# A change to a kernel

A Trainium2 kernel in Tile for eight cores. Each change is traced through the code before it is run; then its result is given, and at the end why.

## The inputs

From the reference program:

~~~python
kernel_name = 'mk_perceiver_d1_seqx_r4_ec94cd'
~~~

The reference program's inputs, by name, type and shape, before any split over the cores:

~~~text
x: bfloat16 [4, 64, 256]
ctx_1024: bfloat16 [4, 1024, 256]
L0_xattn_Wq: bfloat16 [256, 1024]
L0_xattn_Wk: bfloat16 [256, 1024]
L0_xattn_Wv: bfloat16 [256, 1024]
L0_xattn_Wo: bfloat16 [1024, 256]
L0_xattn_bo: bfloat16 [256]
L0_attn_Wq: bfloat16 [256, 256]
L0_attn_Wk: bfloat16 [256, 256]
L0_attn_Wv: bfloat16 [256, 256]
L0_attn_rel_bias_table: bfloat16 [1023, 16]
L0_attn_ln_gamma: bfloat16 [256]
L0_attn_ln_beta: bfloat16 [256]
L0_ffn_Wq: bfloat16 [16, 256, 16]
L0_ffn_Wk: bfloat16 [16, 256, 16]
L0_ffn_Wv: bfloat16 [16, 256, 16]
L0_ffn_gate_W: bfloat16 [256, 8]
L0_ffn_W1: bfloat16 [8, 256, 1024]
L0_ffn_b1: bfloat16 [8, 1024]
L0_ffn_W2: bfloat16 [8, 1024, 256]
L0_ffn_b2: bfloat16 [8, 256]
L0_ffn_ln1_g: bfloat16 [256]
L0_ffn_ln1_b: bfloat16 [256]
L0_ffn_ln2_g: bfloat16 [256]
L0_ffn_ln2_b: bfloat16 [256]
~~~

## The kernel

This version passes the check below.

~~~python
from contextlib import ExitStack
from concourse import mybir
import concourse.bass as bass
from concourse.replica_groups import get_cc_xor_peer_info
BF = mybir.dt.bfloat16
F = mybir.dt.float32
FR = mybir.dt.float32r
ACT = mybir.ActivationFunctionType
OP = mybir.AluOpType
AX = mybir.AxisListType
ET = mybir.EngineType
GROUPS = [list(range(8))]
def input_shard_spec():
    ab = ("core_a", "core_b")
    return {
        "x": (ab, None, None),
        "ctx_1024": (ab, None, None),
        "L0_xattn_Wq": (None, "hbm"),
        "L0_xattn_Wk": (None, "hbm"),
        "L0_xattn_Wv": (None, "hbm"),
        "L0_xattn_Wo": ("hbm", None),
    }
def kernel(tc, ins, outs):
    nc = tc.nc
    V, S, G, T = nc.vector, nc.scalar, nc.gpsimd, nc.tensor
    S.preload_act_table_set("natural_log_exp_and_others")
    with tc.sbuf_pool(name="w", bufs=1) as wp, tc.sbuf_pool(name="a", bufs=1) as ap_, tc.sbuf_pool(name="r", bufs=2) as rp, \
            tc.manual_schedule(engines={ET.PE, ET.Activation, ET.DVE, ET.SP}), ExitStack() as stack:
        def wt(shape, dt, name):
            return wp.tile(shape, dt, name=name)
        def at(shape, dt, name):
            return ap_.tile(shape, dt, name=name)
        def rt(shape, dt, name):
            return rp.tile(shape, dt, name=name)
        peer = at([64, 256], F, "peer")
        ev3 = at([32, 8, 256], BF, "ev3")
        cc = stack.enter_context(tc.collective(replica_groups=GROUPS, shared_outs=[peer[:], ev3[:]], sems=2))
        ld = nc.sync.dma_start
        x_sb = wt([64, 256], BF, "x_sb")
        ld(x_sb[:], ins["x"][0])
        wk = wt([128, 2, 512], BF, "wk")
        ld(wk[:], ins["L0_xattn_Wk"].rearrange("(k p) f -> p k f", p=128))
        wq = wt([128, 2, 512], BF, "wq")
        ld(wq[:], ins["L0_xattn_Wq"].rearrange("(k p) f -> p k f", p=128))
        cv = ins["ctx_1024"][0].rearrange("(t p) d -> p t d", p=128)
        ctx = []
        for q in range(2):
            c_ = wt([128, 4, 256], BF, f"ctx{q}")
            ld(c_[:], cv[:, 4 * q:4 * q + 4])
            ctx.append(c_)
        wv = wt([128, 2, 512], BF, "wv")
        ld(wv[:], ins["L0_xattn_Wv"].rearrange("(k p) f -> p k f", p=128))
        wo = wt([128, 4, 256], BF, "wo")
        ld(wo[:], ins["L0_xattn_Wo"].rearrange("(k p) f -> p k f", p=128))
        def bcast_row(name, nm, n=64):
            t = wt([n, 256], BF, nm)
            ld(t[:], bass.AP(tensor=ins[name], offset=0, ap=[[0, n], [1, 256]]))
            return t
        bo = bcast_row("L0_xattn_bo", "bo")
        waT = []
        for nm in ("q", "k", "v"):
            t = wt([128, 2, 256], BF, "wa" + nm)
            ld(t[:], ins["L0_attn_W" + nm].rearrange("(k p) f -> p k f", p=128))
            waT.append(t)
        brow = wt([64, 64, 16], BF, "brow")
        ld(brow[:].rearrange("p i h -> p (i h)"), bass.AP(tensor=ins["L0_attn_rel_bias_table"], offset=0, ap=[[16, 64], [1, 1024]]))
        ag, ab = bcast_row("L0_attn_ln_gamma", "ag"), bcast_row("L0_attn_ln_beta", "ab")
        wf = []
        for nm in ("q", "k", "v"):
            t = wt([128, 2, 16, 16], BF, "wf" + nm)
            for k in range(2):
                ld(t[:, k], ins["L0_ffn_W" + nm][:, k * 128:(k + 1) * 128, :].rearrange("h p f -> p h f"))
            wf.append(t)
        onesb = wt([128, 512], BF, "onesb")
        V.memset(onesb[:], 1.0)
        ones = wt([128, 128], F, "ones")
        V.memset(ones[:], 1.0)
        eps = wt([128, 1], F, "eps")
        V.memset(eps[:], 1e-5)
        zf = wt([128, 288], F, "zf")
        V.memset(zf[:], 0.0)
        idb = wt([128, 128], BF, "idb")
        G.affine_select(out=idb[:], in_=onesb[:, 0:128], pattern=[[-1, 128]], compare_op=OP.is_equal, fill=0.0, base=0, channel_multiplier=1)
        pv = nc.vector.partition_id()
        par = pv % 2
        ps_ = nc.scalar.partition_id()
        spar = ps_ % 2
        def stats(src, bn=None):
            n = src.shape[0]
            if bn is None:
                bn = rt([64, 6], F, "bn")
                V.bn_stats(bn[0:n], src)
            mv = rt([64, 2], F, "mv")
            V.bn_aggr(mv[0:n], bn[0:n])
            lv = rt([64, 1], F, "lv")
            S.activation(lv[0:n], mv[0:n, 1:2], ACT.Ln, bias=eps[0:n], scale=1.0)
            rs = rt([64, 1], F, "rs")
            S.activation(rs[0:n], lv[0:n], ACT.Exp, scale=-0.5)
            return mv[0:n, 0:1], rs[0:n]
        part = at([64, 256], F, "part")
        xb = at([64, 256], F, "xb")
        QT = [at([128, 2, 128], BF, f"QT{t}") for t in range(4)]
        ctxT = [[at([128, 512], BF, f"ctxT{q}{k}") for k in range(2)] for q in range(2)]
        with tc.psum_pool(name="psU", bufs=8) as pU:
            def ut(shape, dt=F):
                return pU.tile(shape, dt, name="u")
            scr = ut([128, 512])
            def warm(n, w=512):
                for i in range(n):
                    T.matmul(scr[:, 0:w], onesb[:, 0:128], onesb[:, 0:w], start=True, stop=True)
            warm(6)
            wkp = [ut([128, 2, 256], BF) for h in range(2)]
            def wk_tr(h):
                for c in range(2):
                    for k in range(2):
                        T.transpose(wkp[h][:, c, k * 128:(k + 1) * 128], wk[:, k, (2 * h + c) * 128:(2 * h + c + 1) * 128], idb[:])
            wk_tr(0)
            mu, rs = stats(x_sb[:])
            xn = at([64, 256], BF, "xn")
            V.tensor_scalar(xn[:], x_sb[:], mu, rs, op0=OP.subtract, op1=OP.mult)
            xnp = ut([128, 2, 64], BF)
            for k in range(2):
                T.transpose(xnp[:, k], xn[:, k * 128:(k + 1) * 128], idb[0:64, 0:64])
            wk_tr(1)
            wkT = [at([128, 2, 256], BF, f"wkT{h}") for h in range(2)]
            S.copy(wkT[0][:], wkp[0][:])
            xnT = at([128, 2, 64], BF, "xnT")
            V.tensor_copy(xnT[:], xnp[:])
            V.tensor_copy(wkT[1][:], wkp[1][:])
            qp = ut([128, 4, 64])
            for c in range(4):
                for k in range(2):
                    T.matmul(qp[:, c], wq[:, k, c * 128:(c + 1) * 128], xnT[:, k], start=(k == 0), stop=(k == 1))
            qT = at([128, 4, 64], BF, "qT")
            S.activation(qT[:], qp[:], ACT.Copy, scale=0.125)
            warm(1)
            Qp = [ut([128, 2, 2, 2, 64]) for pr in range(2)]
            ctp = {}
            def qk(t):
                pr, h = t // 2, t % 2
                for c in range(2):
                    for k in range(2):
                        T.matmul(Qp[pr][:, h, k, c], wkT[h][64 * pr:64 * pr + 64, c, k * 128:(k + 1) * 128], qT[64 * pr:64 * pr + 64, 2 * h + c], start=True, stop=True)
            def qev(t, eng):
                eng(QT[t][:], Qp[t // 2][:, t % 2].rearrange("p k c i -> p k (c i)"))
            def ctx_tr(q, k):
                ctp[q, k] = ut([128, 4, 128], BF)
                for t in range(4):
                    T.transpose(ctp[q, k][:, t], ctx[q][:, t, k * 128:(k + 1) * 128], idb[:])
            def ctx_ev(q, k, eng):
                eng(ctxT[q][k][:], ctp[q, k][:].rearrange("p a b -> p (a b)"))
            qk(0)
            qk(1)
            ctx_tr(0, 0)
            ctx_tr(0, 1)
            qk(2)
            qk(3)
            ctx_tr(1, 0)
            ctx_tr(1, 1)
            qev(0, V.tensor_copy)
            ctx_ev(0, 0, V.tensor_copy)
            ctx_ev(0, 1, S.copy)
            ctx_ev(1, 0, V.tensor_copy)
            qev(1, S.copy)
            ctx_ev(1, 1, S.copy)
            qev(2, V.tensor_copy)
            qev(3, V.tensor_copy)
        with tc.psum_pool(name="psT", bufs=2) as pT, tc.psum_pool(name="psM", bufs=1) as pM, tc.psum_pool(name="psS", bufs=2) as pS:
            sps, P, sm, Pn, PTp, PT = {}, {}, {}, {}, {}, {}
            def sim(t, q):
                if q == 0:
                    sps[t] = pS.tile([128, 1024], F, name="s")
                for k in range(2):
                    T.matmul(sps[t][:, q * 512:(q + 1) * 512], QT[t][:, k], ctxT[q][k][:], start=(k == 0), stop=(k == 1))
            def mxe(t):
                nm = rt([128, 1], F, "nm")
                V.tensor_reduce(nm[:], sps[t][:], axis=AX.X, op=OP.max, negate=True)
                P[t] = rt([128, 1024], BF, "P")
                sm[t] = rt([128, 1], F, "sm")
                S.activation(P[t][:], sps[t][:], ACT.Exp, bias=nm[:], scale=1.0, accum_out=sm[t][:])
            def norm(t):
                ri = rt([128, 1], F, "ri")
                V.reciprocal(ri[:], sm[t][:])
                Pn[t] = rt([128, 1024], BF, "Pn")
                V.tensor_scalar(Pn[t][:], P[t][:], ri[:], None, op0=OP.mult)
            def tr(t):
                PTp[t] = [pT.tile([128, 4, 128], BF, name="t") for q in range(2)]
                for j in range(8):
                    T.transpose(PTp[t][j // 4][:, j % 4], Pn[t][:, j * 128:(j + 1) * 128], idb[:])
                PT[t] = [rt([128, 4, 128], BF, f"PT{q}") for q in range(2)]
            def pev(t, q):
                (S.copy if q else V.tensor_copy)(PT[t][q][:], PTp[t][q][:])
            ZT = [at([128, 2, 128], BF, f"ZT{t}") for t in range(3)]
            zps = {}
            def zmm(t):
                zps[t] = pM.tile([128, 2, 128], F, name=f"m{t % 2}")
                for j in range(8):
                    for k in range(2):
                        T.matmul(zps[t][:, k], ctx[j // 4][:, j % 4, k * 128:(k + 1) * 128], PT[t][j // 4][:, j % 4], start=(j == 0 and k == 0), stop=(j == 7), skip_group_check=True)
            oT = [at([128, 2, 64], BF, f"oT{h}") for h in range(2)]
            ops = {}
            def out(pr, h, z):
                for c in range(2):
                    hd = 2 * (2 * h + c) + pr
                    for k in range(2):
                        T.matmul(ops[0][64 * pr:64 * pr + 64, h, c], wv[:, k, hd * 64:(hd + 1) * 64], z(k)[:, c * 64:c * 64 + 64], start=(k == 0), stop=(k == 1))
            sim(0, 0)
            sim(0, 1)
            sim(1, 0)
            sim(1, 1)
            mxe(0)
            mxe(1)
            norm(0)
            tr(0)
            sim(2, 0)
            sim(2, 1)
            norm(1)
            pev(0, 0)
            pev(0, 1)
            tr(1)
            sim(3, 0)
            sim(3, 1)
            mxe(2)
            pev(1, 0)
            pev(1, 1)
            zmm(0)
            mxe(3)
            S.copy(ZT[0][:], zps[0][:])
            norm(2)
            zmm(1)
            tr(2)
            norm(3)
            pev(2, 0)
            pev(2, 1)
            tr(3)
            S.copy(ZT[1][:], zps[1][:])
            zmm(2)
            pev(3, 0)
            pev(3, 1)
            ops[0] = pS.tile([128, 2, 2, 64], F, name="s")
            z3 = [pM.tile([128, 128], F, name="m1"), pS.tile([128, 128], F, name="s")]
            ZT3 = [at([128, 128], BF, f"ZT3{k}") for k in range(2)]
            for k in range(2):
                for j in range(8):
                    T.matmul(z3[k][:], ctx[j // 4][:, j % 4, k * 128:(k + 1) * 128], PT[3][j // 4][:, j % 4], start=(j == 0), stop=(j == 7))
                if k == 0:
                    S.copy(ZT[2][:], zps[2][:])
                    out(0, 0, lambda k: ZT[0][:, k])
                    out(0, 1, lambda k: ZT[1][:, k])
                    out(1, 0, lambda k: ZT[2][:, k])
                    S.copy(ZT3[0][:], z3[0][:])
            V.tensor_copy(ZT3[1][:], z3[1][:])
            S.copy(oT[0][:], ops[0][:, 0])
            S.copy(oT[1][0:64], ops[0][0:64, 1])
            out(1, 1, lambda k: ZT3[k][:])
            yp = pM.tile([64, 256], F, name="m0")
            for c in range(2):
                T.matmul(yp[:], oT[0][:, c], wo[:, c], start=(c == 0), stop=False)
            V.tensor_copy(oT[1][64:128], ops[0][64:128, 1])
            for c in range(2):
                T.matmul(yp[:], oT[1][:, c], wo[:, 2 + c], start=False, stop=(c == 1))
            G.tensor_tensor(xb[:], x_sb[:], bo[:], op=OP.add)
            G.tensor_scalar(xb[:], xb[:], 0.5, None, op0=OP.mult)
            V.tensor_tensor(part[:], yp[:], xb[:], op=OP.add)
        for arm in tc.SwitchCoreId([ET.Pool]):
            p = get_cc_xor_peer_info(arm.logical, 1, node_id_4=arm.node_id_4)
            cc.remote_dma(peer[:], part[:], remote_sem=cc.sems[0], pid=p.peer_pid, routing_id=p.peer_routing_id, dma_engine_mask=p.peer_dma_mask)
        cc.wait_inc(cc.sems[0], 16, acquire=[peer[:]])
        W1 = [wt([128, 2, 1024], BF, f"W1_{e}") for e in range(8)]
        W2 = [wt([128, 8, 256], BF, f"W2_{e}") for e in range(8)]
        def ldW1(e):
            ld(W1[e][:], ins["L0_ffn_W1"][e].rearrange("(k p) f -> p k f", p=128))
        def ldW2(e):
            ld(W2[e][:], ins["L0_ffn_W2"][e].rearrange("(k p) f -> p k f", p=128))
        gate = wt([128, 2, 8], BF, "gate")
        ld(gate[:], ins["L0_ffn_gate_W"].rearrange("(k p) e -> p k e", p=128))
        g1, b1r = bcast_row("L0_ffn_ln1_g", "g1", 32), bcast_row("L0_ffn_ln1_b", "b1r", 32)
        g2, b2r = bcast_row("L0_ffn_ln2_g", "g2", 32), bcast_row("L0_ffn_ln2_b", "b2r", 32)
        eb1 = wt([16, 4, 128], BF, "eb1")
        ld(eb1[:], ins["L0_ffn_b1"].rearrange("(a b) (t p) -> (b t) a p", b=2, p=128))
        eb2 = wt([8, 256], BF, "eb2")
        ld(eb2[:], ins["L0_ffn_b2"][:, :])
        for e in range(2):
            ldW1(e)
        gdum = wt([1, 4], F, "gdum")
        ld(gdum[:], part[0:1, 0:4])
        for e in range(2, 8):
            ldW1(e)
        for e in range(8):
            ldW2(e)
        def asel(out, in_, pattern, base, cm, op=OP.is_equal, fill=0.0):
            G.affine_select(out=out, in_=in_, pattern=pattern, compare_op=op, fill=fill, base=base, channel_multiplier=cm)
        idf = wt([128, 128], F, "idf")
        asel(idf[:], ones[:], [[-1, 128]], 0, 1)
        idr = wt([128, 128], FR, "idr")
        G.tensor_copy(idr[:], idf[:])
        m4 = wt([128, 4], F, "m4")
        G.memset(m4[:], 0.0)
        for b in range(2):
            asel(m4[64 * b:64 * b + 64], ones[64 * b:64 * b + 64, 0:4], [[-16, 4]], 0, 1, op=OP.is_ge)
            asel(m4[64 * b:64 * b + 64], m4[64 * b:64 * b + 64], [[16, 4]], 15, -1, op=OP.is_ge)
        qzB, qzC, vblks = [], [], []
        for e in range(2):
            t = wt([128, 2, 64], FR, f"qzB{e}")
            G.tensor_copy(t[:].rearrange("p a b -> p (a b)"), zf[:, 0:128])
            qzB.append(t)
            t = wt([128, 4, 32], FR, f"qzC{e}")
            G.tensor_copy(t[:].rearrange("p a b -> p (a b)"), zf[:, 0:128])
            qzC.append(t)
        for st_ in range(2):
            vb = wt([128, 8, 2, 18], FR, f"vblk{st_}")
            G.tensor_copy(vb[:].rearrange("p a b c -> p (a b c)"), zf[:])
            for b in range(2):
                G.tensor_copy(vb[64 * b:64 * b + 64, :, b, 16:18], ones[64 * b:64 * b + 64, 0:16].rearrange("p (a b) -> p a b", a=8))
            vblks.append(vb)
        Bfr = wt([128, 8, 64], FR, "Bfr")
        arev = wt([64, 2, 64], BF, "arev")
        asel(arev[:], onesb[0:64, 0:128].rearrange("p (a b) -> p a b", a=2), [[0, 2], [1, 64]], -63, 1)
        WF = [t[:].rearrange("p k h f -> p k (h f)") for t in wf]
        negm2 = wt([128, 96], BF, "negm2")
        G.memset(negm2[:], 0.0)
        for b in range(4):
            asel(negm2[32 * b:32 * b + 32], negm2[32 * b:32 * b + 32], [[-1, 96]], 32, 1, op=OP.is_ge, fill=-1e30)
        sel16 = wt([16, 16, 32], BF, "sel16")
        asel(sel16[:], onesb[0:16].rearrange("p (a b) -> p a b", a=16), [[-1, 16], [0, 32]], 0, 1)
        sel2 = wt([8, 8, 32], BF, "sel2")
        asel(sel2[:], onesb[0:8, 0:256].rearrange("p (a b) -> p a b", a=8), [[-1, 8], [0, 32]], 0, 1)
        istk = wt([128, 32], FR, "istk")
        bm = wt([128, 4], F, "bm")
        for b in range(4):
            asel(istk[32 * b:32 * b + 32], ones[32 * b:32 * b + 32, 0:32], [[-1, 32]], 0, 1)
        asel(bm[:], ones[:, 0:4], [[-32, 4]], 0, 1, op=OP.is_ge)
        asel(bm[:], bm[:], [[32, 4]], 31, -1, op=OP.is_ge)
        with tc.psum_pool(name="psB", bufs=7) as pB, tc.psum_pool(name="psW", bufs=1) as pW:
            def pt(shape, dt=F):
                return pB.tile(shape, dt, name="b")
            scr = pW.tile([128, 512], F, name="scr")
            def warm(n, w=512):
                for i in range(n):
                    T.matmul(scr[:, 0:w], onesb[:, 0:128], onesb[:, 0:w], start=True, stop=True)
            WA = []
            for i, t in enumerate(waT):
                ps = pt([128, 2, 256], BF)
                for k in range(2):
                    for e in range(2):
                        T.transpose(ps[:, k, e * 128:(e + 1) * 128], t[:, e, k * 128:(k + 1) * 128], idb[:])
                w = wt([128, 2, 256], BF, f"WA{i}")
                S.copy(w[:], ps[:])
                WA.append(w[:])
            for q in range(2):
                ps = pt([128, 32, 16])
                T.matmul(ps[:].rearrange("p i h -> p (i h)"), arev[:].rearrange("p a b -> p (a b)"), brow[:, 32 * q:32 * q + 32].rearrange("p i h -> p (i h)"), start=True, stop=True)
                for b in range(2):
                    (S.copy if q else V.tensor_copy)(Bfr[64 * b:64 * b + 64, :, 32 * q:32 * q + 32], ps[64 * b:64 * b + 64].rearrange("p i (a b) -> p a b i", b=2)[:, :, b])
            warm(6)
            x1 = at([64, 256], F, "x1")
            V.tensor_tensor(x1[:], part[:], peer[:], op=OP.add)
            def project(src, W, qz, own, vblk):
                ps = pt([128, 2, 64], FR)
                for k in range(2):
                    T.transpose(ps[:, k], src[:, k * 128:(k + 1) * 128], idr[0:64, 0:64])
                xh = rt([128, 2, 64], BF, "xh")
                V.tensor_copy(xh[:], ps[:])
                xl = rt([128, 2, 64], BF, "xl")
                V.tensor_tensor(xl[:], ps[:], xh[:], op=OP.subtract)
                kq = [[pt([128, 64]) for w in range(2)] for e in range(2)]
                for x_ in (xh, xl):
                    for e in range(2):
                        for w in (1, 0):
                            for k in range(2):
                                T.matmul(kq[e][w][:], W[w][:, k, e * 128:(e + 1) * 128], x_[:, k], start=(k == 0 and x_ is xh), stop=(k == 1 and x_ is xl))
                kxs = []
                for e in range(2):
                    kx = rt([128, 4, 64], FR, f"kx{e}")
                    V.tensor_tensor(kx[:], kq[e][1][:].unsqueeze(1).broadcast_to([128, 4, 64]), m4[:].unsqueeze(2).broadcast_to([128, 4, 64]), op=OP.mult)
                    kxs.append(kx)
                    for s in range(2):
                        if own:
                            S.copy(qz[e][64 * s:64 * s + 64, 2 * e + s], kq[e][0][64 * s:64 * s + 64, bass.ds(32 * spar, 32)])
                        else:
                            S.copy(qz[e][64 * s:64 * s + 64, s], kq[e][0][64 * s:64 * s + 64])
                vp = pt([128, 256])
                for x_ in (xh, xl):
                    for k in range(2):
                        for b in range(2):
                            T.matmul(vp[64 * b:64 * b + 64], x_[:, k], W[2][:, k], start=(k == 0 and x_ is xh), stop=(k == 1 and x_ is xl))
                vv = vp[:].rearrange("p (a b f) -> p a b f", a=8, b=2)
                for b in range(2):
                    S.copy(vblk[64 * b:64 * b + 64, :, b, 0:16], vv[64 * b:64 * b + 64, :, b, :])
                return kxs
            def softmax_un(sp, n):
                m = rt([128, n], F, "mx")
                V.tensor_reduce(m[:], sp[:], axis=AX.X, op=OP.max)
                sc = rt([128, n, 64], F, "sc")
                V.tensor_tensor(sc[:], sp[:], m[:].unsqueeze(2).broadcast_to([128, n, 64]), op=OP.subtract)
                pe = rt([128, n * 64], FR, "pe")
                S.activation(pe[:], sc[:].rearrange("p a b -> p (a b)"), ACT.Exp, scale=0.0625)
                return pe
            def ln_apply(os_, n, gam, res, out, bn=None):
                mu, rs = stats(os_, bn)
                tmp = rt([64, 256], F, "lt")
                V.scalar_tensor_tensor(tmp[0:n], os_, mu, gam, op0=OP.subtract, op1=OP.mult)
                V.scalar_tensor_tensor(out, tmp[0:n], rs, res, op0=OP.mult, op1=OP.add)
            mu, rs = stats(x1[:])
            xn1 = at([64, 256], FR, "xn1")
            V.tensor_scalar(xn1[:], x1[:], mu, rs, op0=OP.subtract, op1=OP.mult)
            negm = wt([128, 64], BF, "negm")
            selp = wt([64, 32], FR, "selp")
            V.tensor_copy(negm[:], negm2[:, bass.ds(32 - 32 * par, 64)])
            V.tensor_copy(selp[:], idf[0:64, bass.ds(32 * par, 32)])
            x1b = at([64, 256], F, "x1b")
            G.tensor_tensor(x1b[:], x1[:], ab[:], op=OP.add)
            vblk = vblks[0]
            kxs = project(xn1, WA, qzB, False, vblk)
            sp = []
            for e in range(2):
                p = pt([128, 4, 64])
                T.matmul(p[:].rearrange("p a b -> p (a b)"), qzB[e][:].rearrange("p a b -> p (a b)"), kxs[e][:].rearrange("p a b -> p (a b)"), start=True, stop=True)
                sp.append(p)
            ob = pt([64, 8, 2, 18])
            for a in range(8):
                T.matmul(ob[:, a].rearrange("p b f -> p (b f)"), Bfr[:, a], vblk[:, a].rearrange("p b f -> p (b f)"), start=True, stop=True)
            obs = at([64, 16, 16], F, "obs")
            pes = []
            for e in range(2):
                pes.append(softmax_un(sp[e], 4))
                if e == 0:
                    S.copy(obs[:], ob[:].rearrange("p a b f -> p (a b) f")[:, :, 0:16])
            os_ = at([64, 256], F, "osB")
            os3 = os_[:].rearrange("p (a b) -> p a b", a=16)
            bn2 = at([64, 2, 6], F, "bn2")
            for e in range(2):
                tp = pt([128, 2, 128], FR)
                for c in range(2):
                    T.transpose(tp[:, c], pes[e][:, c * 128:(c + 1) * 128], idr[:])
                pT_ = rt([128, 2, 128], FR, "pT")
                (V.tensor_copy if e == 0 else S.copy)(pT_[:], tp[:])
                o = pt([64, 4, 2, 18])
                for s in range(2):
                    for c in range(2):
                        a = 2 * s + c
                        T.matmul(o[:, a].rearrange("p b f -> p (b f)"), pT_[:, c, s * 64:(s + 1) * 64], vblk[:, 4 * e + a].rearrange("p b f -> p (b f)"), start=True, stop=True)
                o16 = o[:].rearrange("p a b f -> p (a b) f")
                oh = os3[:, 8 * e:8 * e + 8]
                ri = rt([64, 8], F, "riB")
                V.reciprocal(ri[:], o16[:, :, 16])
                V.tensor_tensor(oh, o16[:, :, 0:16], ri[:].unsqueeze(2).broadcast_to([64, 8, 16]), op=OP.mult)
                V.tensor_tensor(oh, oh, obs[:, 8 * e:8 * e + 8], op=OP.add)
                V.bn_stats(bn2[:, e], os_[:, 128 * e:128 * e + 128])
            x2 = at([64, 256], F, "x2")
            ln_apply(os_[:], 64, ag[:], x1b[:], x2[:], bn2)
            mu, rs = stats(x2[:])
            xr = [at([64, 256], FR, f"xr{i}") for i in range(2)]
            n2 = xr[1]
            V.tensor_scalar(n2[:], x2[:], mu, rs, op0=OP.subtract, op1=OP.mult)
            G.tensor_copy(xr[0][:], x2[:])
        with tc.psum_pool(name="psC", bufs=4) as pB, tc.psum_pool(name="psH", bufs=1) as pH:
            def pt(shape, dt=F):
                return pB.tile(shape, dt, name="b")
            hps = [pH.tile([128, 2, 8, 32], F, name=f"h{i}") for i in range(4)]
            for i in range(4):
                T.matmul(hps[i][:].rearrange("p a b c -> p (a b c)"), eb1[:, i], sel16[:].rearrange("p a b -> p (a b)"), start=True, stop=False, skip_group_check=True)
            vblk = vblks[1]
            kxs = project(n2, WF, qzC, True, vblk)
            sp = pt([128, 4, 64])
            spf = sp[:].rearrange("p a b -> p (a b)")
            T.matmul(sp[:], idb[:], negm[:].unsqueeze(1).broadcast_to([128, 4, 64]), start=True, stop=False)
            for e in range(2):
                T.matmul(spf, qzC[e][:].rearrange("p a b -> p (a b)"), kxs[e][:].rearrange("p a b -> p (a b)"), start=False, stop=(e == 1))
            own = pt([32, 2, 256])
            for i in range(2):
                T.matmul(own[:, i], selp[:], xr[i][:], start=True, stop=True)
            pe = softmax_un(sp, 4)
            owns = at([32, 2, 256], F, "owns")
            S.copy(owns[:], own[:])
            n2b = at([32, 256], F, "n2b")
            G.tensor_tensor(n2b[:], owns[:, 1], b1r[:], op=OP.add)
            xb2 = at([32, 256], F, "xb2")
            G.tensor_tensor(xb2[:], owns[:, 0], b2r[:], op=OP.add)
            o = pt([32, 8, 2, 18])
            tp = [pt([128, 128], FR) for c in range(2)]
            for c in range(2):
                T.transpose(tp[c][:], pe[:, c * 128:(c + 1) * 128], idr[:])
            pTs = [rt([128, 128], FR, f"pTc{c}") for c in range(2)]
            V.tensor_copy(pTs[0][:], tp[0][:])
            S.copy(pTs[1][:], tp[1][:])
            for c in range(2):
                for es in range(4):
                    a = 2 * es + c
                    T.matmul(o[:, a].rearrange("p b f -> p (b f)"), pTs[c][:, es * 32:(es + 1) * 32], vblk[:, a].rearrange("p b f -> p (b f)"), start=True, stop=True)
            o16 = o[:].rearrange("p a b f -> p (a b) f")
            ri = at([32, 16], F, "riC")
            V.reciprocal(ri[:], o16[:, :, 16])
            os_ = at([32, 256], F, "osC")
            V.tensor_tensor(os_[:].rearrange("p (a b) -> p a b", a=16), o16[:, :, 0:16], ri[:].unsqueeze(2).broadcast_to([32, 16, 16]), op=OP.mult)
            y = at([32, 256], F, "y")
            ln_apply(os_[:], 32, g1[:], n2b[:], y[:])
            xy = at([32, 256], F, "xy")
            G.tensor_tensor(xy[:], xb2[:], y[:], op=OP.add)
            yps = pt([128, 2, 32])
            for k in range(2):
                T.transpose(yps[:, k], y[:, k * 128:(k + 1) * 128], idf[0:32, 0:32])
            yT = at([128, 2, 4, 32], BF, "yT")
            V.tensor_copy(yT[:], yps[:].unsqueeze(2).broadcast_to([128, 2, 4, 32]))
            yTl = at([128, 2, 4, 32], BF, "yTl")
            V.tensor_tensor(yTl[:], yps[:].unsqueeze(2).broadcast_to([128, 2, 4, 32]), yT[:], op=OP.subtract)
            o2 = [pt([128, 256]) for g in range(2)]
            def gemm1(e):
                for t in range(8):
                    for k in range(2):
                        T.matmul(hps[e // 2][:, e % 2, t], W1[e][:, k, t * 128:(t + 1) * 128], yT[:, k, 0], start=False, stop=(k == 1 and t == 7 and e % 2 == 1), skip_group_check=True)
            hs = [at([128, 2, 8, 32], BF, f"hs{i}") for i in range(4)]
            def relu(i):
                if i % 2 == 0:
                    S.activation(hs[i][:], hps[i][:], ACT.Relu)
                else:
                    V.tensor_scalar(hs[i][:], hps[i][:], 0.0, None, op0=OP.max)
            def gemm2(g):
                for t in range(8):
                    for c in range(4):
                        e = 4 * g + c
                        T.matmul(o2[g][32 * c:32 * c + 32], hs[e // 2][:, e % 2, t], W2[e][:, t], start=False, stop=(t == 7), skip_group_check=True)
            for g in range(2):
                T.matmul(o2[g][:], sel2[:, 4 * g:4 * g + 4].rearrange("p a b -> p (a b)"), eb2[:], start=True, stop=False, skip_group_check=True)
            gemm1(0)
            lg = pt([128, 8])
            for y_ in (yT, yTl):
                for k in range(2):
                    T.matmul(lg[:], y_[:, k].rearrange("p a b -> p (a b)"), gate[:, k], start=(k == 0 and y_ is yT), stop=(k == 1 and y_ is yTl))
            for e in range(1, 8):
                gemm1(e)
            m8 = at([128, 8], F, "m8")
            ls = at([128, 8], F, "ls")
            V.tensor_copy(ls[:], lg[:])
            V.max(m8[:], ls[:])
            nm1 = at([128, 1], F, "nm1")
            V.tensor_scalar(nm1[:], m8[:, 0:1], -1.0, None, op0=OP.mult)
            ex = at([128, 8], F, "ex")
            S.activation(ex[:], ls[:], ACT.Exp, bias=nm1[:], scale=1.0)
            relu(0)
            wx = at([128, 2, 4], F, "wx")
            den = at([128, 1], F, "den")
            V.scalar_tensor_tensor(wx[:].rearrange("p a b -> p (a b)"), ls[:], m8[:, 1:2], ex[:], op0=OP.is_ge, op1=OP.mult, accum_out=den[:])
            relu(1)
            gemm2(0)
            rd = at([128, 1], F, "rd")
            V.reciprocal(rd[:], den[:])
            wm = at([128, 2, 4], F, "wm")
            V.tensor_tensor(wm[:], wx[:], bm[:].unsqueeze(1).broadcast_to([128, 2, 4]), op=OP.mult)
            wr = at([128, 2], F, "wr")
            V.tensor_reduce(wr[:], wm[:], axis=AX.X, op=OP.add)
            w2 = at([128, 2], F, "w2")
            V.tensor_scalar(w2[:], wr[:], rd[:], None, op0=OP.mult)
            relu(2)
            relu(3)
            gemm2(1)
            os2 = [at([128, 256], FR, f"os2{g}") for g in range(2)]
            S.activation(os2[0][:], o2[0][:], ACT.Identity, scale=w2[:, 0:1])
            V.tensor_scalar(os2[1][:], o2[1][:], w2[:, 1:2], None, op0=OP.mult)
            fp = pt([32, 256])
            for g in range(2):
                T.matmul(fp[:], istk[:], os2[g][:], start=(g == 0), stop=(g == 1))
            fo = at([32, 256], BF, "fo")
            ln_apply(fp[:], 32, g2[:], xy[:], fo[:])
            inc = cc.remote_dma_broadcast_einops(ev3[:], fo[:], remote_sem=cc.sems[1], repeat="R p f -> S p R f")
            cc.wait_inc(cc.sems[1], inc, acquire=[ev3[:]])
            ld(outs[0].rearrange("b (u t) d -> t b u d", u=2), ev3[:].rearrange("p (b u) f -> p b u f", u=2))
~~~

## The check

Each version is built for the chip and then run in the instruction-level simulator with its race detector on. The run must end, and the outputs must be finite and agree with the reference within bounds. A version can fail by a data race, a semaphore race, a deadlock, NaN or inf, wrong values, a read of memory that it has not written, or a refusal by the build. The simulator fills memory that was never written with NaN and refuses most reads of bytes that still belong to an earlier tile. Tile gives a tile its slot at its first write; tiles of one tag take their slots in the order in which the code first writes them, while other ready work may be reordered; a deadlock over slots is found when the kernel is built. The race detector takes semaphore waits and drains, with what follows from them, as order. Queue order serves between TensorE's matmuls and transposes, except in the row-tile case below; on another engine it does not order a compute instruction's write after an earlier compute instruction's read, whatever the distance. It also counts as data races, when nothing orders them, two engines on one PSUM bank and 32-partition quadrant, reads included; two matmuls from different row tiles of one tiling mode into one bank and quadrant; and two Pool instructions in which different Q7 cores both read or both write the same 16 partitions, the cores being counted from each operand's start partition. A wait on an engine's compute instruction covers its earlier compute instructions. Most reads of SBUF or PSUM bytes last written under another tensor's name are refused, padding included.

## Change 1, to the kernel above

~~~diff
--- before.py
+++ after.py
@@ -101,10 +101,12 @@
         xb = at([64, 256], F, "xb")
         QT = [at([128, 2, 128], BF, f"QT{t}") for t in range(4)]
         ctxT = [[at([128, 512], BF, f"ctxT{q}{k}") for k in range(2)] for q in range(2)]
-        with tc.psum_pool(name="psU", bufs=8) as pU:
+        with tc.psum_pool(name="psS", bufs=2) as pS:
+          with tc.psum_pool(name="psU", bufs=4) as pU:
             def ut(shape, dt=F):
                 return pU.tile(shape, dt, name="u")
-            scr = ut([128, 512])
+            scr = pS.tile([128, 1024], F, name="s")
+            Qp = pS.tile([128, 2, 2, 2, 2, 64], F, name="s")
             def warm(n, w=512):
                 for i in range(n):
                     T.matmul(scr[:, 0:w], onesb[:, 0:128], onesb[:, 0:w], start=True, stop=True)
@@ -133,39 +135,35 @@
                     T.matmul(qp[:, c], wq[:, k, c * 128:(c + 1) * 128], xnT[:, k], start=(k == 0), stop=(k == 1))
             qT = at([128, 4, 64], BF, "qT")
             S.activation(qT[:], qp[:], ACT.Copy, scale=0.125)
-            warm(1)
-            Qp = [ut([128, 2, 2, 2, 64]) for pr in range(2)]
             ctp = {}
             def qk(t):
                 pr, h = t // 2, t % 2
                 for c in range(2):
                     for k in range(2):
-                        T.matmul(Qp[pr][:, h, k, c], wkT[h][64 * pr:64 * pr + 64, c, k * 128:(k + 1) * 128], qT[64 * pr:64 * pr + 64, 2 * h + c], start=True, stop=True)
+                        T.matmul(Qp[:, pr, h, k, c], wkT[h][64 * pr:64 * pr + 64, c, k * 128:(k + 1) * 128], qT[64 * pr:64 * pr + 64, 2 * h + c], start=True, stop=True)
             def qev(t, eng):
-                eng(QT[t][:], Qp[t // 2][:, t % 2].rearrange("p k c i -> p k (c i)"))
+                eng(QT[t][:], Qp[:, t // 2, t % 2].rearrange("p k c i -> p k (c i)"))
             def ctx_tr(q, k):
                 ctp[q, k] = ut([128, 4, 128], BF)
                 for t in range(4):
                     T.transpose(ctp[q, k][:, t], ctx[q][:, t, k * 128:(k + 1) * 128], idb[:])
             def ctx_ev(q, k, eng):
                 eng(ctxT[q][k][:], ctp[q, k][:].rearrange("p a b -> p (a b)"))
-            qk(0)
-            qk(1)
             ctx_tr(0, 0)
+            for t in range(4):
+                qk(t)
             ctx_tr(0, 1)
-            qk(2)
-            qk(3)
             ctx_tr(1, 0)
             ctx_tr(1, 1)
             qev(0, V.tensor_copy)
             ctx_ev(0, 0, V.tensor_copy)
             ctx_ev(0, 1, S.copy)
             ctx_ev(1, 0, V.tensor_copy)
-            qev(1, S.copy)
             ctx_ev(1, 1, S.copy)
             qev(2, V.tensor_copy)
             qev(3, V.tensor_copy)
-        with tc.psum_pool(name="psT", bufs=2) as pT, tc.psum_pool(name="psM", bufs=1) as pM, tc.psum_pool(name="psS", bufs=2) as pS:
+            qev(1, S.copy)
+          with tc.psum_pool(name="psT", bufs=2) as pT, tc.psum_pool(name="psM", bufs=1) as pM:
             sps, P, sm, Pn, PTp, PT = {}, {}, {}, {}, {}, {}
             def sim(t, q):
                 if q == 0:
@@ -174,7 +172,13 @@
                     T.matmul(sps[t][:, q * 512:(q + 1) * 512], QT[t][:, k], ctxT[q][k][:], start=(k == 0), stop=(k == 1))
             def mxe(t):
                 nm = rt([128, 1], F, "nm")
-                V.tensor_reduce(nm[:], sps[t][:], axis=AX.X, op=OP.max, negate=True)
+                if t == 0:
+                    nm2 = rt([128, 2], F, "nm2")
+                    for q in range(2):
+                        V.tensor_reduce(nm2[:, q:q + 1], sps[t][:, q * 512:(q + 1) * 512], axis=AX.X, op=OP.max, negate=True)
+                    V.tensor_tensor(nm[:], nm2[:, 0:1], nm2[:, 1:2], op=OP.min)
+                else:
+                    V.tensor_reduce(nm[:], sps[t][:], axis=AX.X, op=OP.max, negate=True)
                 P[t] = rt([128, 1024], BF, "P")
                 sm[t] = rt([128, 1], F, "sm")
                 S.activation(P[t][:], sps[t][:], ACT.Exp, bias=nm[:], scale=1.0, accum_out=sm[t][:])
@@ -208,6 +212,18 @@
             sim(0, 1)
             sim(1, 0)
             sim(1, 1)
+            WAps, WA = {}, {}
+            def wa_tr(i, pool, name):
+                WAps[i] = pool.tile([128, 2, 256], BF, name=name)
+                for k in range(2):
+                    for e in range(2):
+                        T.transpose(WAps[i][:, k, e * 128:(e + 1) * 128], waT[i][:, e, k * 128:(k + 1) * 128], idb[:])
+            def wa_ev(i):
+                w = wt([128, 2, 256], BF, f"WA{i}")
+                S.copy(w[:], WAps[i][:])
+                WA[i] = w[:]
+            wa_tr(0, pM, "m0")
+            wa_tr(1, pM, "m1")
             mxe(0)
             mxe(1)
             norm(0)
@@ -218,6 +234,8 @@
             pev(0, 0)
             pev(0, 1)
             tr(1)
+            wa_ev(0)
+            wa_ev(1)
             sim(3, 0)
             sim(3, 1)
             mxe(2)
@@ -331,28 +349,25 @@
             asel(istk[32 * b:32 * b + 32], ones[32 * b:32 * b + 32, 0:32], [[-1, 32]], 0, 1)
         asel(bm[:], ones[:, 0:4], [[-32, 4]], 0, 1, op=OP.is_ge)
         asel(bm[:], bm[:], [[32, 4]], 31, -1, op=OP.is_ge)
-        with tc.psum_pool(name="psB", bufs=7) as pB, tc.psum_pool(name="psW", bufs=1) as pW:
+        pW = stack.enter_context(tc.psum_pool(name="psW", bufs=1))
+        with tc.psum_pool(name="psB", bufs=7) as pB:
             def pt(shape, dt=F):
                 return pB.tile(shape, dt, name="b")
             scr = pW.tile([128, 512], F, name="scr")
             def warm(n, w=512):
                 for i in range(n):
                     T.matmul(scr[:, 0:w], onesb[:, 0:128], onesb[:, 0:w], start=True, stop=True)
-            WA = []
-            for i, t in enumerate(waT):
-                ps = pt([128, 2, 256], BF)
-                for k in range(2):
-                    for e in range(2):
-                        T.transpose(ps[:, k, e * 128:(e + 1) * 128], t[:, e, k * 128:(k + 1) * 128], idb[:])
-                w = wt([128, 2, 256], BF, f"WA{i}")
-                S.copy(w[:], ps[:])
-                WA.append(w[:])
+            wa_tr(2, pB, "b")
+            wa_ev(2)
+            Bps = []
             for q in range(2):
                 ps = pt([128, 32, 16])
                 T.matmul(ps[:].rearrange("p i h -> p (i h)"), arev[:].rearrange("p a b -> p (a b)"), brow[:, 32 * q:32 * q + 32].rearrange("p i h -> p (i h)"), start=True, stop=True)
+                Bps.append(ps)
+            warm(8)
+            def b_ev(q):
                 for b in range(2):
-                    (S.copy if q else V.tensor_copy)(Bfr[64 * b:64 * b + 64, :, 32 * q:32 * q + 32], ps[64 * b:64 * b + 64].rearrange("p i (a b) -> p a b i", b=2)[:, :, b])
-            warm(6)
+                    S.copy(Bfr[64 * b:64 * b + 64, :, 32 * q:32 * q + 32], Bps[q][64 * b:64 * b + 64].rearrange("p i (a b) -> p a b i", b=2)[:, :, b])
             x1 = at([64, 256], F, "x1")
             V.tensor_tensor(x1[:], part[:], peer[:], op=OP.add)
             def project(src, W, qz, own, vblk):
@@ -363,16 +378,17 @@
                 V.tensor_copy(xh[:], ps[:])
                 xl = rt([128, 2, 64], BF, "xl")
                 V.tensor_tensor(xl[:], ps[:], xh[:], op=OP.subtract)
-                kq = [[pt([128, 64]) for w in range(2)] for e in range(2)]
+                kqt = [pt([128, 2, 64]) for w in range(2)]
+                kq = [[kqt[w][:, e] for w in range(2)] for e in range(2)]
                 for x_ in (xh, xl):
-                    for e in range(2):
-                        for w in (1, 0):
+                    for w in (1, 0):
+                        for e in range(2):
                             for k in range(2):
-                                T.matmul(kq[e][w][:], W[w][:, k, e * 128:(e + 1) * 128], x_[:, k], start=(k == 0 and x_ is xh), stop=(k == 1 and x_ is xl))
+                                T.matmul(kq[e][w], W[w][:, k, e * 128:(e + 1) * 128], x_[:, k], start=(k == 0 and e == 0 and x_ is xh), stop=(k == 1 and x_ is xl), skip_group_check=True)
                 kxs = []
                 for e in range(2):
                     kx = rt([128, 4, 64], FR, f"kx{e}")
-                    V.tensor_tensor(kx[:], kq[e][1][:].unsqueeze(1).broadcast_to([128, 4, 64]), m4[:].unsqueeze(2).broadcast_to([128, 4, 64]), op=OP.mult)
+                    V.tensor_tensor(kx[:], kq[e][1].unsqueeze(1).broadcast_to([128, 4, 64]), m4[:].unsqueeze(2).broadcast_to([128, 4, 64]), op=OP.mult)
                     kxs.append(kx)
                     for s in range(2):
                         if own:
@@ -380,21 +396,22 @@
                         else:
                             S.copy(qz[e][64 * s:64 * s + 64, s], kq[e][0][64 * s:64 * s + 64])
                 vp = pt([128, 256])
-                for x_ in (xh, xl):
+                def vmm(lo):
+                    x_ = xl if lo else xh
                     for k in range(2):
                         for b in range(2):
-                            T.matmul(vp[64 * b:64 * b + 64], x_[:, k], W[2][:, k], start=(k == 0 and x_ is xh), stop=(k == 1 and x_ is xl))
-                vv = vp[:].rearrange("p (a b f) -> p a b f", a=8, b=2)
-                for b in range(2):
-                    S.copy(vblk[64 * b:64 * b + 64, :, b, 0:16], vv[64 * b:64 * b + 64, :, b, :])
-                return kxs
+                            T.matmul(vp[64 * b:64 * b + 64], x_[:, k], W[2][:, k], start=(k == 0 and not lo), stop=(k == 1 and lo), skip_group_check=True)
+                def vev():
+                    vv = vp[:].rearrange("p (a b f) -> p a b f", a=8, b=2)
+                    for b in range(2):
+                        S.copy(vblk[64 * b:64 * b + 64, :, b, 0:16], vv[64 * b:64 * b + 64, :, b, :])
+                return kxs, vmm, vev
             def softmax_un(sp, n):
-                m = rt([128, n], F, "mx")
-                V.tensor_reduce(m[:], sp[:], axis=AX.X, op=OP.max)
-                sc = rt([128, n, 64], F, "sc")
-                V.tensor_tensor(sc[:], sp[:], m[:].unsqueeze(2).broadcast_to([128, n, 64]), op=OP.subtract)
+                m = rt([128, n], FR, "mx")
+                V.tensor_reduce(m[:], sp[:], axis=AX.X, op=OP.max, negate=True)
+                T.matmul(sp[:], idr[:], m[:].unsqueeze(2).broadcast_to([128, n, 64]), start=False, stop=True, skip_group_check=True)
                 pe = rt([128, n * 64], FR, "pe")
-                S.activation(pe[:], sc[:].rearrange("p a b -> p (a b)"), ACT.Exp, scale=0.0625)
+                S.activation(pe[:], sp[:].rearrange("p a b -> p (a b)"), ACT.Exp, scale=0.0625)
                 return pe
             def ln_apply(os_, n, gam, res, out, bn=None):
                 mu, rs = stats(os_, bn)
@@ -402,6 +419,8 @@
                 V.scalar_tensor_tensor(tmp[0:n], os_, mu, gam, op0=OP.subtract, op1=OP.mult)
                 V.scalar_tensor_tensor(out, tmp[0:n], rs, res, op0=OP.mult, op1=OP.add)
             mu, rs = stats(x1[:])
+            b_ev(0)
+            b_ev(1)
             xn1 = at([64, 256], FR, "xn1")
             V.tensor_scalar(xn1[:], x1[:], mu, rs, op0=OP.subtract, op1=OP.mult)
             negm = wt([128, 64], BF, "negm")
@@ -411,21 +430,21 @@
             x1b = at([64, 256], F, "x1b")
             G.tensor_tensor(x1b[:], x1[:], ab[:], op=OP.add)
             vblk = vblks[0]
-            kxs = project(xn1, WA, qzB, False, vblk)
+            kxs, vmm, vev = project(xn1, WA, qzB, False, vblk)
+            vmm(False)
             sp = []
             for e in range(2):
                 p = pt([128, 4, 64])
-                T.matmul(p[:].rearrange("p a b -> p (a b)"), qzB[e][:].rearrange("p a b -> p (a b)"), kxs[e][:].rearrange("p a b -> p (a b)"), start=True, stop=True)
+                T.matmul(p[:].rearrange("p a b -> p (a b)"), qzB[e][:].rearrange("p a b -> p (a b)"), kxs[e][:].rearrange("p a b -> p (a b)"), start=True, stop=True, skip_group_check=True)
                 sp.append(p)
+            vmm(True)
+            vev()
+            pes = [softmax_un(sp[e], 4) for e in range(2)]
             ob = pt([64, 8, 2, 18])
             for a in range(8):
                 T.matmul(ob[:, a].rearrange("p b f -> p (b f)"), Bfr[:, a], vblk[:, a].rearrange("p b f -> p (b f)"), start=True, stop=True)
             obs = at([64, 16, 16], F, "obs")
-            pes = []
-            for e in range(2):
-                pes.append(softmax_un(sp[e], 4))
-                if e == 0:
-                    S.copy(obs[:], ob[:].rearrange("p a b f -> p (a b) f")[:, :, 0:16])
+            S.copy(obs[:], ob[:].rearrange("p a b f -> p (a b) f")[:, :, 0:16])
             os_ = at([64, 256], F, "osB")
             os3 = os_[:].rearrange("p (a b) -> p a b", a=16)
             bn2 = at([64, 2, 6], F, "bn2")
@@ -454,23 +473,29 @@
             n2 = xr[1]
             V.tensor_scalar(n2[:], x2[:], mu, rs, op0=OP.subtract, op1=OP.mult)
             G.tensor_copy(xr[0][:], x2[:])
-        with tc.psum_pool(name="psC", bufs=4) as pB, tc.psum_pool(name="psH", bufs=1) as pH:
+        with tc.psum_pool(name="psC", bufs=5) as pB, tc.psum_pool(name="psH", bufs=1) as pH:
             def pt(shape, dt=F):
                 return pB.tile(shape, dt, name="b")
-            hps = [pH.tile([128, 2, 8, 32], F, name=f"h{i}") for i in range(4)]
-            for i in range(4):
+            hps = [pH.tile([128, 2, 8, 32], F, name=f"h{i}") for i in range(2)]
+            def hbias(i):
                 T.matmul(hps[i][:].rearrange("p a b c -> p (a b c)"), eb1[:, i], sel16[:].rearrange("p a b -> p (a b)"), start=True, stop=False, skip_group_check=True)
+            hbias(0)
+            hbias(1)
             vblk = vblks[1]
-            kxs = project(n2, WF, qzC, True, vblk)
             sp = pt([128, 4, 64])
             spf = sp[:].rearrange("p a b -> p (a b)")
             T.matmul(sp[:], idb[:], negm[:].unsqueeze(1).broadcast_to([128, 4, 64]), start=True, stop=False)
+            warm(5)
+            kxs, vmm, vev = project(n2, WF, qzC, True, vblk)
+            vmm(False)
             for e in range(2):
                 T.matmul(spf, qzC[e][:].rearrange("p a b -> p (a b)"), kxs[e][:].rearrange("p a b -> p (a b)"), start=False, stop=(e == 1))
+            vmm(True)
+            vev()
+            pe = softmax_un(sp, 4)
             own = pt([32, 2, 256])
             for i in range(2):
                 T.matmul(own[:, i], selp[:], xr[i][:], start=True, stop=True)
-            pe = softmax_un(sp, 4)
             owns = at([32, 2, 256], F, "owns")
             S.copy(owns[:], own[:])
             n2b = at([32, 256], F, "n2b")
@@ -497,18 +522,26 @@
             ln_apply(os_[:], 32, g1[:], n2b[:], y[:])
             xy = at([32, 256], F, "xy")
             G.tensor_tensor(xy[:], xb2[:], y[:], op=OP.add)
+            o2 = [pt([128, 256]) for g in range(2)]
+            for g in range(2):
+                T.matmul(o2[g][:], sel2[:, 4 * g:4 * g + 4].rearrange("p a b -> p (a b)"), eb2[:], start=True, stop=False, skip_group_check=True)
+            hps += [pt([128, 2, 8, 32]) for i in range(2)]
+            hbias(2)
+            hbias(3)
+            warm(4)
             yps = pt([128, 2, 32])
             for k in range(2):
                 T.transpose(yps[:, k], y[:, k * 128:(k + 1) * 128], idf[0:32, 0:32])
+            yT0 = at([128, 2, 32], BF, "yT0")
+            V.tensor_copy(yT0[:], yps[:])
             yT = at([128, 2, 4, 32], BF, "yT")
-            V.tensor_copy(yT[:], yps[:].unsqueeze(2).broadcast_to([128, 2, 4, 32]))
+            V.tensor_copy(yT[:], yT0[:].unsqueeze(2).broadcast_to([128, 2, 4, 32]))
             yTl = at([128, 2, 4, 32], BF, "yTl")
             V.tensor_tensor(yTl[:], yps[:].unsqueeze(2).broadcast_to([128, 2, 4, 32]), yT[:], op=OP.subtract)
-            o2 = [pt([128, 256]) for g in range(2)]
             def gemm1(e):
                 for t in range(8):
                     for k in range(2):
-                        T.matmul(hps[e // 2][:, e % 2, t], W1[e][:, k, t * 128:(t + 1) * 128], yT[:, k, 0], start=False, stop=(k == 1 and t == 7 and e % 2 == 1), skip_group_check=True)
+                        T.matmul(hps[e // 2][:, e % 2, t], W1[e][:, k, t * 128:(t + 1) * 128], yT0[:, k], start=False, stop=(k == 1 and t == 7 and e % 2 == 1), skip_group_check=True)
             hs = [at([128, 2, 8, 32], BF, f"hs{i}") for i in range(4)]
             def relu(i):
                 if i % 2 == 0:
@@ -520,8 +553,6 @@
                     for c in range(4):
                         e = 4 * g + c
                         T.matmul(o2[g][32 * c:32 * c + 32], hs[e // 2][:, e % 2, t], W2[e][:, t], start=False, stop=(t == 7), skip_group_check=True)
-            for g in range(2):
-                T.matmul(o2[g][:], sel2[:, 4 * g:4 * g + 4].rearrange("p a b -> p (a b)"), eb2[:], start=True, stop=False, skip_group_check=True)
             gemm1(0)
             lg = pt([128, 8])
             for y_ in (yT, yTl):
~~~

### Trace

1. Hunks in order.
- psS (two 4 KiB slots, tag "s") opens early, around psU (4 slots) and then psT/psM. `scr` and a single `Qp` take tag "s".
- `warm(1)` goes; `Qp[pr]` becomes `Qp[:, pr]`; qk, ctx_tr and qev are reordered.
- `mxe(0)` reduces in halves through `nm2` [128,2].
- `wa_tr`/`wa_ev` 0 and 1 move forward onto tags m0 and m1.
- psW moves to `stack`; WA 2, `Bps`, `b_ev` and warm(8) replace the old setup.
- `project`: `kqt` packs two e's per bank; `vmm`/`vev` are split off.
- `softmax_un`: -max is added by a TensorE matmul.
- Stage B and C calls are reordered; psC has 5 slots, psH has h0 and h1.
- `o2`, `hps[2:]`, `hbias` and `yT0` are placed around `yps`.

2. PSUM space. psS 2x2 banks + psU 4 = 8. Then psS 4 + psT 2 + psM 2 (m0, m1) = 8. Then psW 1 + psB 7 = 8. Then psW 1 + psC 5 + psH 2 = 8. The with lines stand at columns 8 and 10 and the bodies at 12, so the nesting parses. The stack closes psW after psC and psH.

3. Tag "s". First writes: scr, Qp, sps0, sps1, sps2, sps3, ops, z3[1]. sps0 follows scr, whose last writer is `warm(6)` on the same queue. sps1 may take Qp's slot once all four qev are done; those need only qk. sps0 is written full width by sim(0,0) and sim(0,1) before the reads, so no bytes of scr are read.

4. Does `Qp` put two row tiles in one bank? The pr step is 2*2*2*64 = 512 fp32 = 2 KiB, so pr=0 (rows 0-63) fills one bank and pr=1 (rows 64-127) the next. The Trainium skill's PSUM page forbids different row tiles in one bank and quadrant; here the banks differ. qev(0) on V and qev(1) on S read one bank of one tensor, where Tile serializes pairs of engines.

5. Tag "u", 4 slots. First writes: wkp0, xnp, wkp1, qp, ctp00, ctp01, ctp10, ctp11. The four ctp tiles need the releases by `S.copy(wkT[0]...)`, the `xnT` copy, the `wkT[1]` copy and the `qT` activation, all earlier in the queues and none waiting for a ctp. No cycle.

6. `mxe(0)`: each half gives -max, and `OP.min` of the two is -max of the whole. nm2 columns 0 and 1 are both written before the tensor_tensor. Each half is one bank that sim has completed. Values agree with the single reduction.

7. m0: WAps0, zps0, zps2, yp; m1: WAps1, zps1, z3[0]. Does zmm(0) wait on something behind it? It needs wa_ev(0), on ACT after pev(0,1), which needs tr(0), before zmm(0) on PE. wa_ev needs wa_tr, also earlier. zmm's first matmul has start at j=0, k=0, clearing the bank. The waT loads are on SP near the start, with no waits on these. `WA` is a dict, and project uses `W[0]`, `W[1]`, `W[2]`; keys 0 to 2 are all set before the call.

8. psB tag "b" first writes: WAps2, Bps0, Bps1, ps, kqt1, kqt0, vp, which makes seven. sp0, sp1 and ob then need releases: wa_ev(2), b_ev(0), b_ev(1). On ACT these precede the qz copies that sp needs anyway. Bps is read only by b_ev, and Bfr is fully written (q=0,1; b=0,1) before the ob matmuls. tp and o follow on ps, kqt and vp, whose readers are earlier.

9. kqt accumulation. Order x_, w, e, k. For w=1: (xh, e0, k0) start clears the bank and overwrites columns 0-63; k1 adds; (e1, k0) has start=False on clear bits of columns 64-127, so it overwrites; k1 adds; the xl pass adds to both. The same for w=0 in its own bank. This is the one-first_mm-per-bank idiom that the Trainium skill's PSUM page allows for disjoint columns. V reads kqt[1] and S reads kqt[0], in different banks.

10. vmm. xh matmuls with start for each b half (different quadrants); later xl matmuls add. Between them PE writes only sp banks, so the bits of vp stand. xh and xl are read in vmm before the next project's tiles need their slots. vev comes after vmm(True).

11. softmax_un. `idr` is FR, `m` is FR, so both operands match. idr.T @ broadcast(-max) gives -max in every column of its block; start=False adds because the sp matmul set those bits on all 256 columns. A rounding of -max to FR shifts all 64 scores of a group alike, and column 16 of o carries the matching sum, so the ratio holds. In stage C, -1e30 plus a finite value stays large negative, and Exp gives 0. V reads sp, PE writes, ACT reads: one tensor, tracked. The reduction is a max, not a sum, so a low-precision accumulation check has little ground. The Trainium skill does not say whether an FR moving operand may have inner step 0; no printed line decides it. The stage C group ended with stop at e=1, and the new matmul carries `skip_group_check=True`.

12. pe: rt has two slots and pes holds both; stage C's pe needs the release of pes[0], whose transposes are earlier on PE. obs is still written before its add.

13. psC tag "b", five slots. First writes: sp, ps, kqt1, kqt0, vp, own, tp0, tp1, o, o2_0, o2_1, hps2, hps3, yps, lg, fp. Own comes after the softmax matmul, so sp's Exp needs nothing behind it. At yps the live ones are o2_0, o2_1, hps2, hps3, yps: exactly five.

14. Can lg get a slot? By strict rotation lg would be the 15th tile, slot 5, that of o2_0, which lives past gemm2: a cycle. Tile, however, takes slots from a free pool, and yps is released after `yTl`, a V op ahead of lg that needs only yps and yT. So lg takes yps's slot; fp takes lg's after `ls` is copied, or another. Closed by the free pool.

15. hbias(2), hbias(3) write all 512 columns with start before gemm1 of e=4 to 7; o2's bias matmuls precede gemm2, and nothing else starts in those banks. `hps +=` extends the list that gemm1 and relu index. warm(5), warm(4) write scr in psW, still open.

16. yT0 = bf16(yps) [128,2,32]; yT copies it to four replicas; yTl = yps - yT as before. gemm1 reads `yT0[:, k]`, [128,32], in place of `yT[:, k, 0]`: same values, and written earlier.

17. SBUF: sc (two 1 KiB slots) goes; nm2 and yT0 add little.

18. Weighing. No certain fault was found. The riskiest new access is lg's slot in the full five-slot psC, closed by the free pool and the `yTl` read that frees yps; next is the FR step-0 matmul in softmax_un, a possible build refusal. The forecast is that the version passes.

Verdict before the run: it passes the check (chance of passing: 75 in 100).

### Result

The version passed the check.

## Why change 1 passed

A near version deadlocked:

~~~text
concourse.bass_interp.DeadlockException: Deadlock detected!
Tile b_1340 (needed by I-1345, InstMatmult from kernel.py::386) is waiting for a slot of tag 'b' (without tag= or offset=, a tile's tag is its name) of pool 'psC' (bufs=3); all of that tag's slots are held by b_1323, b_1337, b_1338.
If the tiles on a line above must be live at the same time, raise bufs= for their tag or give some of them another tag.
Core 0, ins I-1346, InstMatmult from kernel.py::386 deadlocked waiting for instruction I-1345, InstMatmult from kernel.py::386 to start in instruction I-1346
[cut]
~~~

From that version to this one (the hunks that bear on the fault; 4 others are left out):

~~~diff
--- before.py
+++ after.py
@@ -379,14 +379,15 @@
                 xl = rt([128, 2, 64], BF, "xl")
                 V.tensor_tensor(xl[:], ps[:], xh[:], op=OP.subtract)
-                kq = [[pt([128, 64]) for w in range(2)] for e in range(2)]
+                kqt = [pt([128, 2, 64]) for w in range(2)]
+                kq = [[kqt[w][:, e] for w in range(2)] for e in range(2)]
                 for x_ in (xh, xl):
-                    for e in range(2):
-                        for w in (1, 0):
+                    for w in (1, 0):
+                        for e in range(2):
                             for k in range(2):
-                                T.matmul(kq[e][w][:], W[w][:, k, e * 128:(e + 1) * 128], x_[:, k], start=(k == 0 and x_ is xh), stop=(k == 1 and x_ is xl))
+                                T.matmul(kq[e][w], W[w][:, k, e * 128:(e + 1) * 128], x_[:, k], start=(k == 0 and e == 0 and x_ is xh), stop=(k == 1 and x_ is xl), skip_group_check=True)
                 kxs = []
                 for e in range(2):
                     kx = rt([128, 4, 64], FR, f"kx{e}")
-                    V.tensor_tensor(kx[:], kq[e][1][:].unsqueeze(1).broadcast_to([128, 4, 64]), m4[:].unsqueeze(2).broadcast_to([128, 4, 64]), op=OP.mult)
+                    V.tensor_tensor(kx[:], kq[e][1].unsqueeze(1).broadcast_to([128, 4, 64]), m4[:].unsqueeze(2).broadcast_to([128, 4, 64]), op=OP.mult)
                     kxs.append(kx)
                     for s in range(2):
@@ -473,10 +474,12 @@
             V.tensor_scalar(n2[:], x2[:], mu, rs, op0=OP.subtract, op1=OP.mult)
             G.tensor_copy(xr[0][:], x2[:])
-        with tc.psum_pool(name="psC", bufs=3) as pB, tc.psum_pool(name="psH", bufs=1) as pH:
+        with tc.psum_pool(name="psC", bufs=5) as pB, tc.psum_pool(name="psH", bufs=1) as pH:
             def pt(shape, dt=F):
                 return pB.tile(shape, dt, name="b")
-            hps = [pH.tile([128, 2, 8, 32], F, name=f"h{i}") for i in range(4)]
-            for i in range(4):
+            hps = [pH.tile([128, 2, 8, 32], F, name=f"h{i}") for i in range(2)]
+            def hbias(i):
                 T.matmul(hps[i][:].rearrange("p a b c -> p (a b c)"), eb1[:, i], sel16[:].rearrange("p a b -> p (a b)"), start=True, stop=False, skip_group_check=True)
+            hbias(0)
+            hbias(1)
             vblk = vblks[1]
             sp = pt([128, 4, 64])
@@ -520,5 +523,11 @@
             xy = at([32, 256], F, "xy")
             G.tensor_tensor(xy[:], xb2[:], y[:], op=OP.add)
-            warm(6)
+            o2 = [pt([128, 256]) for g in range(2)]
+            for g in range(2):
+                T.matmul(o2[g][:], sel2[:, 4 * g:4 * g + 4].rearrange("p a b -> p (a b)"), eb2[:], start=True, stop=False, skip_group_check=True)
+            hps += [pt([128, 2, 8, 32]) for i in range(2)]
+            hbias(2)
+            hbias(3)
+            warm(4)
             yps = pt([128, 2, 32])
             for k in range(2):
~~~

The tightest place is tag "b" of psC. In the passing version `pB` has `bufs=5`, and after the stage C softmax the tiles `o2[0]`, `o2[1]`, `hps[2]`, `hps[3]` and `yps` are live together: exactly five. The next tile, `lg`, is first written after `gemm1(0)`. It can take the slot of `yps`, whose last reader is the `yTl` subtraction, a VectorE instruction that waits for nothing behind `lg`.

The near version had `bufs=3`, and its message says that a tile of tag 'b' in psC, needed by a matmul, found all three slots held. By the first hunk's line numbers, line 386 of the near version is the `kq` matmul in `project`. There `kq = [[pt([128, 64]) for w in range(2)] for e in range(2)]` makes four tiles, and the loop over `xh` then `xl` leaves every one unfinished until the `xl` pass; `sp` is first written earlier and is needed later. Five live tiles do not fit three slots.

The lines that prevent this are `kqt = [pt([128, 2, 64]) for w in range(2)]` with `bufs=5`, paid for by leaving only two tiles in psH. The packing stays correct through `start=(k == 0 and e == 0 and x_ is xh)`: one clear per bank, so e=1 overwrites its own clear columns, as the Trainium skill's PSUM page states. The deciding slot rule comes from the message.

The trace in hindsight. The forecast was right. Steps 9, 13 and 14 decided it: packing, five live tiles, and `lg` reusing a freed slot.

Step 14's numbers hold: in step 13's list `lg` is 15th and `o2_0` is 10th, and both map to slot 5 under rotation. The message also fits its free pool: read with line 386, the holders b_1323, b_1337 and b_1338 are `sp` and the two `kq[0]` tiles, and under rotation over three slots the second `kq[0]` tile, fourth after `sp`, `ps` and the first, would already have waited for `sp`.

Step 13 counts live tiles only at `yps`; at `project` `sp`, `kqt1`, `kqt0` and `vp` are four of five, also enough. 

The run settles step 11's doubt for build and simulator: the FR broadcast operand is accepted. A chip run is not run.

To carry over. When tiles are moved into a smaller PSUM tag, count the tiles live at once at each first write, including accumulators that a later pass still adds to; when two groups open at once then share a bank and quadrant, check that only the first matmul there starts with a clear.
